# A change to a kernel

A Trainium2 kernel in raw Bass. Each change is traced through the code before it is run; then its result is given, and at the end why.

## The inputs

From the reference program:

~~~python
kernel_name = 'mk_prb_d1_jaxref_r4_4993da'
_drawn_inputs = setup_inputs
def setup_inputs(seed: int=0):
    np.random.seed(seed)
    _w = jnp.asarray
    def _L0_attn_setup():
        import jax, jax.numpy as jnp
        import numpy as np
        EMBED_DIM = 256
        NUM_HEADS = 16
        HEAD_DIM = EMBED_DIM // NUM_HEADS
        LN_EPS = 1e-05
        def _layernorm(x, g, b):
            mu = jnp.mean(x, axis=-1, keepdims=True)
            var = jnp.mean(jnp.square(x - mu), axis=-1, keepdims=True)
            return (x - mu) * jax.lax.rsqrt(var + LN_EPS) * g + b
        key = jax.random.key(seed)
        ks = jax.random.split(key, 5)
        N, L, C = (32, 577, EMBED_DIM)
        x = jax.random.normal(ks[0], (N, L, C), dtype=jnp.float32)
        ln1_g = jnp.ones((C,), dtype=jnp.float32)
        ln1_b = jnp.zeros((C,), dtype=jnp.float32)
        w_in = jax.random.normal(ks[1], (3 * C, C), dtype=jnp.float32) * C ** (-0.5)
        b_in = jax.random.normal(ks[2], (3 * C,), dtype=jnp.float32) * 0.02
        w_out = jax.random.normal(ks[3], (C, C), dtype=jnp.float32) * C ** (-0.5)
        b_out = jax.random.normal(ks[4], (C,), dtype=jnp.float32) * 0.02
        return {'x': x, 'ln1_g': ln1_g, 'ln1_b': ln1_b, 'w_in': w_in, 'b_in': b_in, 'w_out': w_out, 'b_out': b_out}
    _L0_attn_in = _L0_attn_setup()
    def _L0_ffn_setup():
        import jax, jax.numpy as jnp
        import numpy as np
        EMB = 256
        FF = 4 * EMB
        def _ternary(w):
            scale = jnp.maximum(jnp.mean(jnp.abs(w)), 1e-08)
            w_t = jnp.clip(jnp.round(w / scale), -1.0, 1.0)
            return w + jax.lax.stop_gradient(w_t - w)
        key = jax.random.key(seed)
        kx, k1, k2, kb1, kb2 = jax.random.split(key, 5)
        x = jax.random.normal(kx, (4, 512, EMB), dtype=jnp.float32)
        lim1 = 1.0 / np.sqrt(EMB)
        lim2 = 1.0 / np.sqrt(FF)
        W1 = jax.random.uniform(k1, (FF, EMB), jnp.float32, -lim1, lim1)
        b1 = jax.random.uniform(kb1, (FF,), jnp.float32, -lim1, lim1)
        W2 = jax.random.uniform(k2, (EMB, FF), jnp.float32, -lim2, lim2)
        b2 = jax.random.uniform(kb2, (EMB,), jnp.float32, -lim2, lim2)
        return {'x': x, 'W1': W1, 'b1': b1, 'W2': W2, 'b2': b2}
    _L0_ffn_in = _L0_ffn_setup()
    _d = {'L0_attn_x': _L0_attn_in['x'], 'L0_attn_ln1_g': _L0_attn_in['ln1_g'], 'L0_attn_ln1_b': _L0_attn_in['ln1_b'], 'L0_attn_w_in': _L0_attn_in['w_in'], 'L0_attn_b_in': _L0_attn_in['b_in'], 'L0_attn_w_out': _L0_attn_in['w_out'], 'L0_attn_b_out': _L0_attn_in['b_out'], 'L0_ffn_W1': _L0_ffn_in['W1'], 'L0_ffn_b1': _L0_ffn_in['b1'], 'L0_ffn_W2': _L0_ffn_in['W2'], 'L0_ffn_b2': _L0_ffn_in['b2']}
    _x0 = _d['L0_attn_x']
    _d['L0_attn_x'] = jax.random.normal(jax.random.fold_in(jax.random.key(seed), 1), (2, 2048, 256), dtype=_x0.dtype)
    del _x0
    return _d
def setup_inputs(seed=0):
    import zlib
    import numpy as np
    out = dict(_drawn_inputs(seed))
    spreads = {'L0_attn_ln1_g': (1.0, 0.6), 'L0_attn_ln1_b': (0.0, 0.8)}
    factors = {'L0_attn_w_in': 8.0,
     'L0_attn_b_in': 8.0,
     'L0_attn_w_out': 8.0,
     'L0_attn_b_out': 64.0,
     'L0_ffn_b1': 25.32,
     'L0_ffn_b2': 64.0}
    for name, (base, spread) in spreads.items():
        noise = np.random.default_rng([zlib.crc32(name.encode()), seed]).standard_normal(out[name].shape)
        drawn = base * np.exp(spread * noise) if base else spread * noise
        out[name] = jnp.asarray(drawn.astype(out[name].dtype))
    for name, factor in factors.items():
        out[name] = (out[name] * factor).astype(out[name].dtype)
    return out
~~~

## The kernel

This version passes the check below. Parts that the changes do not touch are left out, as marked.

~~~python
from contextlib import ExitStack
import concourse.bass as bass
from concourse import mybir
F32 = mybir.dt.float32
F16 = mybir.dt.float16
I32 = mybir.dt.int32
ALU = mybir.AluOpType
ACT = mybir.ActivationFunctionType
AX = mybir.AxisListType
ds = bass.ds
P = 128
EPS = 1e-5
BANK = 512
ROT = 3
ROWS = 48
KROWS = 50
TILE = 64
TOP = 2.0 ** 12
SHIFT = 2.0 ** 15
EXPONENT = 0x7F800000
XS = 256.0
HTOP = 2.0 ** 14
AHEAD = 2
STEPS = 4
WARM = 16
PERIOD = "BBAPBBAPBBAPBBAP"
def wait(eng, sem, value):
    if not isinstance(value, int) or value > 0:
        eng.wait_ge(sem, value)
def attention_ffn(nc, x, cols, rows, w_qv, w_o, w_1, w_2, ident, out):
    NB, L, C = x.shape
    FF = w_1.shape[1] // (C // P)
    D = 16
    H = C // D
    NH = NB * H
    KC = C // P
    KF = FF // P
    NBLK = L // P
    NCH = L // BANK
    TG = BANK // P
    NT = NB * L // P
    NG = NT // TG
    HC = P // D
    NPER = NBLK // 2
    NA = NBLK * (NCH // 2)
    NE = NBLK * NCH
    W = 2 * BANK
    HALF = BANK // 2
    SCALE = 1.0 / float(D) ** 0.5
# ... lines 50 to 52 left out
    q_dram = nc.dram_tensor("q_parts", (2, C, NB * L), F16, kind="Internal").ap()
    o_dram = nc.dram_tensor("o_heads", (NH, NCH, 2 * D, BANK), F32, kind="Internal").ap()
    r_dram = nc.dram_tensor("o_recip", (NH, NCH, BANK), F32, kind="Internal").ap()
    ctx = ExitStack()
    with ctx:
        def sb(name, shape, dt=F32):
            return ctx.enter_context(nc.sbuf_tensor(name, shape, dt))
        def sem(name):
            return ctx.enter_context(nc.semaphore(name))
# ... lines 62 to 66 left out
        wo = sb("wo", [P, KC, C])
        w1 = sb("w1", [P, KC * FF])
        w2 = sb("w2", [P, KF * C])
        w1t = sb("w1_ternary", [P, KC, FF], F16)
        w2t = sb("w2_ternary", [P, KF, C], F16)
        idf = sb("ident_f32", [P, P])
        idh = sb("ident_f16", [P, P], F16)
        ones = sb("ones", [P, P])
        col = sb("columns", [P, 3 * KC + KF])
        g_col, b_col, bq_col = (col[:, n * KC:(n + 1) * KC] for n in range(3))
        b1_col = col[:, 3 * KC:3 * KC + KF]
        row = sb("rows", [P, 4, C])
        bq_row, bv_row, bo_row, b2_row = (row[:, n, :] for n in range(4))
# ... lines 80 to 85 left out
        expo = sb("minus_half", [P, 2, TG])
# ... lines 87 to 143 left out
        def parts_of(g):
            return hp_last if g == NG - 1 else hp
# ... lines 146 to 148 left out
        qry = [sb(f"qry{i}", [P, L], F16) for i in range(ROT)]
        vst = sb("v_ones", [P, NBLK, 2 * D])
        prob = [w1, w2]
        part_max = [sb(f"part_max{i}", [P, NBLK, 2]) for i in range(2)]
        rise = sb("max_rise", [P, NBLK])
        shift = sb("max_shift", [P, 2, NBLK])
        max_rest = sb("max_rest", [P, NBLK])
        unit = sb("shift_unit", [P, NBLK])
        max_split = sb("max_split", [P, 2, NBLK], F16)
        max_rows = sb("max_rows", [2 * NBLK, P], F16)
        o_sb = sb("o_evacuated", [P, BANK])
        def flat(t):
            return t[:, :, :].rearrange("p a b -> p (a b)")
        def f32(t, n):
            return flat(t).bitcast(F32)[:, n * BANK:(n + 1) * BANK]
        pieces = [(0, H), (H, H + HC), (H + HC, NH - 1)]
# ... lines 165 to 169 left out
        NTILE = NT0 + NCH
        HR = P - D
# ... lines 172 to 178 left out
        def o_parts(g, k):
            if g < NCH:
                return on[KC * g + k]
            return on_rest[g - NCH] if k else on[NT0 + g - NCH]
        ps = ctx.enter_context(nc.psum_tensor("ps", [P, 8 * BANK], F32))
        def bank(b, n=1):
            return ps[:, b * BANK:(b + n) * BANK]
        tr_x = [bank(0), bank(1)]
# ... lines 187 to 192 left out
        b_wq, sum_b1 = pq[1][:, C:C + KC], pq[1][:, C + KC:C + KC + 1]
        pa = [bank(0, 2), bank(2, 2)]
        pb = [bank(4), bank(5), bank(7)]
        pv = bank(6)
        pv_last = [bank(0), bank(6)]
        py = bank(2)
        pb_last = [bank(3), bank(7), bank(4), bank(5)]
        pl = [bank(1)] * (3 * TG - 1) + [bank(0), bank(4), bank(5), bank(7), bank(3)]
        s_id = sem("ident_loaded")
        s_col = sem("columns_loaded")
        s_row = sem("rows_loaded")
        s_wqv = sem("wq_wv_loaded")
        s_wo = sem("wo_loaded")
        s_w = [sem("w1_loaded"), sem("w2_loaded")]
        s_c = sem("ones_done")
        s_pc = sem("pool_constants")
        s_pad = sem("key_units_copied")
        s_x = [sem(f"x_loaded{g}") for g in range(NG)]
        s_idh = sem("ident_f16_done")
        s_abs = sem("q_bound_abs")
        s_qb = sem("q_bound_psum")
        s_sg = sem("sigma_dve")
        s_wa = sem("weight_abs_sums")
        s_wp = sem("weight_scales")
        s_wd = sem("weight_dve")
# ... lines 218 to 237 left out
        s_vd = sem("v_done")
# ... lines 239 to 244 left out
        s_lh = sem("first_half_loaded")
        s_ld = [sem(f"head_loaded{i}") for i in range(ROT)]
        s_a = sem("pass_a")
        s_r = sem("row_max")
        s_m = sem("row_max_pool")
        s_mp = sem("max_split_pool")
        s_mt = sem("max_transposed")
        s_mc = sem("max_copied")
        s_mr = sem("max_rows_in_place")
        s_b = sem("pass_b")
        s_e = sem("exp_done")
        s_vs = sem("v_staged")
        s_pv = sem("pv_done")
        s_o = sem("o_evacuated")
# ... lines 259 to 280 left out
        BETWEEN = (0, 1, 3, 5)
        BETWEEN_LAST = (1, 2, 3, 4, 5, 6)
        ROWS_AT = (2, 1, 1, 0)
        ROWS_AT_LAST = (2, 2, 2, 0)
        EARLY = 6
        HALF_GROUPS = NG // NB // 2
        HALF_STEPS = NBLK // 2
        assert HALF_STEPS + len(BETWEEN) * (NG - 1 - NG // NB) + EARLY + len(BETWEEN_LAST) == NA
        assert HALF_STEPS == len(BETWEEN) * HALF_GROUPS
        FILL = 2
        def row_step(h, a):
            if h:
                return a // 2, a % 2
            if a < HALF_STEPS:
                return a, 0
            if a < 2 * HALF_STEPS:
                return a - HALF_STEPS, 1
            return a // 2, a % 2
        def tile(c):
            return TILE * (c % 2)
        def a_step(eng, h, v, a):
            pair = pa[a % 2]
            wait(eng, s_r, NA * h + a - 1)
            blk, side = row_step(h, a)
            for j in range(2):
                c = 2 * side + j
                r = tile(c)
                mm = eng.matmul(pair[:, j * BANK:(j + 1) * BANK], key[v][r:r + ROWS, blk * P:(blk + 1) * P],
                                qry[v][r:r + ROWS, c * BANK:(c + 1) * BANK], start=True, stop=True)
            mm.then_inc(s_a, 1)
        MAX_AT = 56
        EVAC_AT = 4
        TURNS = NE + 1
        assert ROT * TURNS % len(pb) == 0
        def ring_bank(k, i, last):
            if last:
                return pb_last[i % len(pb_last)]
            return pb[(TURNS * k + i + (i >= MAX_AT)) % len(pb)]
        def max_bank(k):
            return pb[(TURNS * ((k + ROT - 1) % ROT) + MAX_AT) % len(pb)][:, 0:P // 2].bitcast(F16)
        def max_transpose(eng, h, k):
            eng.wait_ge(s_mp, h + 1)
            wait(eng, s_e, NE * (h - 1) + MAX_AT - len(pb) + 1)
            eng.transpose(max_bank(k)[0:2 * NBLK, 0:P], max_split[:, :, :].rearrange("p s k -> p (s k)"), idh[:, :]).then_inc(s_mt, 1)
        def pv_half(eng, h, kb, x):
            whole = kb == 0
            if whole and x == 0:
                return
            if x == 0 or whole:
                eng.wait_ge(s_e, NE * h + NCH * (kb + 1))
                if kb % (NBLK // 2) == 0:
                    eng.wait_ge(s_vs, 2 * h + 1 + kb // (NBLK // 2))
                if kb == 0:
                    wait(eng, s_o, h)
            c0, c1 = (0, BANK) if whole else (x * HALF, (x + 1) * HALF)
            for c in range(NCH):
                mm = eng.matmul(pv[32 * c:32 * c + 2 * D, c0:c1], vst[:, kb, :],
                                prob[kb % 2][:, c * BANK + c0:c * BANK + c1], start=(kb == 0), stop=(kb == NBLK - 1 and x == 1))
            if x:
                mm.then_inc(s_pv, 1)
        def b_chunk(eng, h, v, kb, c):
            i = NCH * kb + c
            if i == 0:
                eng.wait_ge(s_mr, 32 * (h + 1))
            if h == 0 and i == 2:
                eng.wait_ge(s_ra, 2 * NG - 1)
            if i == MAX_AT + len(pb) - 1:
                eng.wait_ge(s_mc, h + 2)
            elif MAX_AT <= i < MAX_AT + len(pb) - 1:
                eng.wait_ge(s_e, NE * h + i - len(pb) + 2)
            else:
                wait(eng, s_e, NE * h + i - len(pb) + 1)
            r = tile(c)
            eng.matmul(ring_bank(v, i, False), key[v][r:r + KROWS, kb * P:(kb + 1) * P],
                       qry[v][r:r + KROWS, c * BANK:(c + 1) * BANK], start=True, stop=True).then_inc(s_b, 1)
        def pe_head(eng, j, k, fill=None):
            h = j * ROT + k
            first = h == 0
            left = NH - 1 - h
            i, kb, x = 0, -1, 0
            for q in range(NPER):
                steps = iter([(1 if q + AHEAD < NPER else 2, STEPS * ((q + AHEAD) % NPER) + n) for n in range(STEPS)])
                for what in PERIOD:
                    if what == "B":
                        if i == MAX_AT:
                            max_transpose(eng, h + 1, (k + 1) % ROT)
                        b_chunk(eng, h, k % ROT, i // NCH, i % NCH)
                        i += 1
                    elif what == "P":
                        if first and kb + x <= 0:
                            for _ in range(FILL):
                                fill()
                        elif kb >= 0:
                            if first and kb == 0:
                                eng.wait_ge(s_ra, 2 * NG)
                            pv_half(eng, h, kb, x)
                        elif not first:
                            pv_half(eng, h - 1, NBLK - 1, x)
                        kb, x = kb + x, 1 - x
                    else:
                        ahead, a = next(steps)
                        if left >= ahead:
                            if a == 0:
                                eng.wait_ge(s_ld[(k + ahead) % ROT], 128 * (j + (k + ahead) // ROT + 1))
                            a_step(eng, h + ahead, (k + ahead) % ROT, a)
        def last_at(n):
            return [m for m in range(NBLK) if min(m // TG * TG + TG + 1 + m % TG, NBLK) == n]
        def last_chunk(eng, i):
            h, v = NH - 1, (NH - 1) % ROT
            kb, c = i % NBLK, i // NBLK
            if i == 0:
                eng.wait_ge(s_mr, 32 * (h + 1))
            eng.wait_ge(s_e, NE * h + i - len(pb_last) + 1)
            r = tile(i)
            eng.matmul(ring_bank(v, i, True), key[v][r:r + KROWS, kb * P:(kb + 1) * P],
                       qry[v][r:r + KROWS, c * BANK:(c + 1) * BANK], start=True, stop=True).then_inc(s_b, 1)
        def pv_block(eng, n):
            h, c, k0 = NH - 1, n // TG, n % TG * NCH
            eng.wait_ge(s_e, NE * h + NCH * (n + 1))
            if n == 0 or n == 2:
                eng.wait_ge(s_vs, 2 * h + 1 + n // 2)
            if k0 == 0 and c:
                eng.wait_ge(s_o, h + c - 1)
            for j in range(NCH):
                mm = eng.matmul(pv_last[c % 2][32 * j:32 * j + 2 * D, :], vst[:, k0 + j, :],
                                prob[n % 2][:, j * BANK:(j + 1) * BANK], start=(k0 == 0), stop=(k0 == NBLK - NCH))
            mm.then_inc(s_pv, 1)
        def project(eng, n, j):
            g, t = n // 2, 2 * (n % 2) + j
            if j == 0:
# ... lines 411 to 414 left out
                else:
                    eng.wait_ge(s_on, 3 * (NT0 + g - NCH + 1))
                    eng.wait_ge(s_kn, g - NCH + 1)
                wait(eng, s_yd, n)
            terms = [(k, a, b) for k in range(KC) for a, b in ((0, 0), (1, 0), (0, 1))]
            for m, (k, a, b) in enumerate(terms):
# ... lines 421 to 425 left out
        def project_last(eng, m):
            c, t = m // TG, m % TG
            eng.wait_ge(s_o, NH + c)
            if m < 3 * TG - 1:
                wait(eng, s_ld2, m)
            eng.matmul(pl[m][:, 0:C + 1], o_last[c % 2][:, t * P:(t + 1) * P], wl[:, :], start=True, stop=True).then_inc(s_yl, 1)
        def pe_last(eng):
# ... lines 433 to 447 left out
                project(eng, n, 1)
                if n < NBLK - 1:
                    for m in last_at(n):
                        project_last(eng, m)
            for m in last_at(NBLK)[1:]:
                project_last(eng, m)
        NPC = 4
        block = ctx.enter_context(nc.Block())
        @block.sync
        def _(sp):
            def load_x(g):
                sp.dma_start(resid[:, g * TG:(g + 1) * TG, :], x_v[g]).then_inc(s_x[g], 16)
            load_x(0)
# ... lines 461 to 464 left out
            for g in range(2, NG):
                load_x(g)
            sp.wait_ge(s_pc, NPC)
            pads = [(k, r) for k in key for r in (ROWS, TILE + ROWS)]
            for k, r in pads[1:]:
                sp.dma_start(k[r:r + 2, :], key[0][ROWS:KROWS, :]).then_inc(s_pad, 16)
            sp.wait_ge(s_wz, 1)
            sp.wait_ge(s_sg, 8)
# ... lines 473 to 475 left out
            def store_q(g):
                sp.wait_ge(s_q2, KC * (g + 1))
                for k in range(KC):
                    sp.dma_start(q_dram[:, k * P:(k + 1) * P, g * BANK:(g + 1) * BANK].rearrange("s p n -> p s n"),
                                 qp[:, k, :, :]).then_inc(s_qs, 16)
            def load_columns(h, v, c0, n, s):
                b, hh = h // H, h % H
                src = q_dram[:, ds(hh * D, D), ds(b * L + c0, n)]
                k, q = key[v][:, c0:c0 + n], qry[v][:, c0:c0 + n]
                for r in (0, TILE):
                    sp.dma_start(k[r:r + 2 * D, :], src).then_inc(s, 16)
                    sp.dma_start(k[r + 2 * D:r + 3 * D, :], src[0]).then_inc(s, 16)
                    sp.dma_start(q[r:r + 2 * D, :], src[0:1].to_broadcast((2, D, n))).then_inc(s, 16)
                    sp.dma_start(q[r + 2 * D:r + 3 * D, :], src[1]).then_inc(s, 16)
            def load_head(h, v):
                load_columns(h, v, 0, L, s_ld[v])
            def max_rows_in(h, v):
                sp.wait_ge(s_mc, h + 1)
                for r in (0, TILE):
                    sp.dma_start(qry[v][r + ROWS:r + KROWS, :].rearrange("s (k p) -> s k p", p=P), max_rows[:, :]).then_inc(s_mr, 16)
            def store_o(h):
                sp.wait_ge(s_o, h + 1)
                sp.dma_start(o_dram[h].rearrange("c r n -> (c r) n"), o_sb[:, :]).then_inc(s_os, 16)
            sp.wait_ge(s_pad, 16 * (2 * ROT - 1))
            for g in range(HALF_GROUPS):
                store_q(g)
# ... lines 502 to 514 left out
            def sums_in(n):
                h0, h1 = pieces[n]
                sp.wait_ge(s_os, 16 * h1)
                sp.dma_start(sums[n], o_dram[h0:h1, :, D, :].rearrange("h c n -> (h c) n")).then_inc(s_sl, 16)
            def recip_out(n):
                h0, h1 = pieces[n]
                sp.wait_ge(s_rc, n + 1)
                sp.dma_start(r_dram[h0:h1].rearrange("h c n -> (h c) n"), rsum[n]).then_inc(s_rw, 16)
            def load_pair(j):
                sp.wait_ge(s_rw, 16 if KC * j < NT0 else 32)
                wait(sp, s_on, 3 * 2 * (j - 1))
                for n in range(2 * j, 2 * j + 2):
                    h0, c = (n % KC * HC, n // KC) if n < NT0 else (H, n - NT0)
                    sp.dma_start(o_tile[n % 4], o_dram[h0:h0 + HC, c, 0:D, :]).then_inc(s_ol[j % 2], 16)
                    sp.dma_start(r_tile[n % 4],
                                 r_dram[h0:h0 + HC, c:c + 1, :].to_broadcast((HC, D, BANK))).then_inc(s_ol[j % 2], 16)
            def load_rest(j, t, src):
                sp.dma_start(t, src).then_inc(s_kl[j], 16)
            PIECE_AT = {H + 1: 0, H + HC + 1: 1}
            PAIR_AT = {H + 4 + j: j for j in range(NT0 // 2)}
            PAIR_AT.update({H + HC + 4 + j: NT0 // 2 + j for j in range((NTILE - NT0) // 2)})
            for h in range(1, NH):
                if h + 2 < NH:
                    sp.wait_ge(s_b, NE * h)
                    load_head(h + 2, (h + 2) % ROT)
                store_o(h - 1)
# ... lines 541 to 556 left out
            for g in range(NG):
                rows = [(0, TG)] if g + 1 < NG else [(t, t + 1) for t in range(TG)]
                sp.wait_ge(s_yd, 2 * (g + 1))
                for t0, t1 in rows:
                    wait(sp, s_ld2, TG * (g - NCH) + t1 if g >= NCH else 0)
                    sp.dma_start(out_v[g][:, t0:t1, :], resid[:, g * TG + t0:g * TG + t1, :]).then_inc(s_out, 16)
            sp.wait_ge(s_out, 16 * (NG - 1 + TG))
        @block.gpsimd
        def _(pool):
            sets = [(expo[:, :, :], -0.5), (vst[:, :, :], 1.0), (unit[:, :], -1.0 / SHIFT),
                    (key[0][TILE // 2:TILE, :], SHIFT)]
            for n, (dst, value) in enumerate(sets):
                pool.memset(dst, value).then_inc(s_pc, 1)
                pool.wait_ge(s_pc, n + 1)
            pool.memset(wl[:, :], 0.0).then_inc(s_wz, 1)
            def rsqrt(g):
                pool.wait_ge(s_ln, 4 * g + 3)
                pool.tensor_tensor(rstd[:, :, :], veps[:, :, :], expo[:, :, :], ALU.pow).then_inc(s_rs, 1)
            def replicate(g):
                pool.wait_ge(s_fc, 2 * (g + 1))
                wait(pool, s_ft, g)
                pool.tensor_copy(f_rep[:, :, :], f_col[:, g % 2, :].unsqueeze(2).to_broadcast((P, TG, P))).then_inc(s_fp, 1)
            rsqrt(0)
# ... lines 580 to 585 left out
            def add_bias(g):
                pool.wait_ge(s_ra, 2 * (g + 1))
                for t in range(g * TG, (g + 1) * TG):
                    last = pool.tensor_tensor(resid[:, t, :], resid[:, t, :], bias_row[:, :], ALU.add)
                last.then_inc(s_xb, 1)
            def stage(h, n):
                b, hh = h // H, h % H
                k0 = n * NBLK // 2
                pool.tensor_copy(vst[:, k0:k0 + NBLK // 2, 0:D],
                                 v_all[:, ds(b * NBLK + k0, NBLK // 2), ds(hh * D, D)]).then_inc(s_vs, 1)
            def split_max(h):
                low, high = part_max[h % 2][:, :, 0], part_max[h % 2][:, :, 1]
                pool.wait_ge(s_r, NA * (h + 1))
                pool.tensor_tensor(rise[:, :], high, low, ALU.subtract).then_inc(s_m, 1)
                pool.tensor_tensor(shift[:, 0, :], low, unit[:, :], ALU.mult).then_inc(s_m, 1)
                pool.wait_ge(s_m, 4 * h + 1)
                pool.tensor_scalar(shift[:, 1, :], rise[:, :], 0.0, -1.0 / SHIFT, ALU.max, ALU.mult).then_inc(s_m, 1)
                pool.wait_ge(s_m, 4 * h + 3)
                wait(pool, s_mt, h)
                pool.tensor_tensor(max_split[:, 0, :], shift[:, 0, :], shift[:, 1, :], ALU.add)
                pool.tensor_tensor(max_rest[:, :], shift[:, 0, :], shift[:, 1, :], ALU.add).then_inc(s_m, 1)
                pool.wait_ge(s_m, 4 * h + 4)
                pool.tensor_tensor(max_split[:, 1, :], max_rest[:, :], max_split[:, 0, :], ALU.subtract).then_inc(s_mp, 1)
            pool.wait_ge(s_vd, 2 * NG // NB)
            stage(0, 0)
            stage(0, 1)
            split_max(0)
            pool.wait_ge(s_row, 17)
            for g in range(NG):
                add_bias(g)
            pool.wait_ge(s_vd, 2 * NG)
            def normalise(j):
                pool.wait_ge(s_ol[j % 2], 64 * (j // 2 + 1))
                for n in range(2 * j, 2 * j + 2):
                    o = o_tile[n % 4]
                    pool.tensor_tensor(o, o, r_tile[n % 4], ALU.mult).then_inc(s_on, 1)
                    pool.wait_ge(s_on, 3 * n + 1)
                    pool.tensor_copy(on[n][:, 0, :], o).then_inc(s_on, 1)
                    pool.wait_ge(s_on, 3 * n + 2)
                    pool.tensor_tensor(on[n][:, 1, :], o, on[n][:, 0, :], ALU.subtract).then_inc(s_on, 1)
            PAIR_AT = {H + 5 + j: j for j in range(NT0 // 2)}
# ... lines 627 to 636 left out
        def _(dve):
            dve.memset(ones[:, :], 1.0).then_inc(s_c, 1)
            def ternary(j, src, dst):
                n = 4 * j
                dve.wait_ge(s_wp, j + 1)
                dve.tensor_scalar(thr[:, j:j + 1], total[j], 1.0 / (FF * C), 1e-8,
                                  ALU.mult, ALU.max).then_inc(s_wd, 1)
                dve.wait_ge(s_wd, n + 1)
                dve.tensor_scalar(half[:, j:j + 1], thr[:, j:j + 1], 0.5, None, ALU.mult)
                dve.tensor_scalar(nhalf[:, j:j + 1], thr[:, j:j + 1], -0.5, None, ALU.mult).then_inc(s_wd, 1)
                dve.wait_ge(s_wd, n + 2)
                dve.tensor_scalar(below, src[:, :], nhalf[:, j:j + 1], None, ALU.is_lt).then_inc(s_wd, 1)
                dve.wait_ge(s_wd, n + 3)
                dve.scalar_tensor_tensor(out=dst[:, :, :].rearrange("p k n -> p (k n)"), in0=src[:, :],
                                         scalar=half[:, j:j + 1], in1=below, op0=ALU.is_gt,
                                         op1=ALU.subtract).then_inc(s_wd, 1)
            def stats_of(g):
                x = resid[:, g * TG:(g + 1) * TG, :]
                dve.wait_ge(s_x[g], 16)
                for t in range(TG):
                    last = dve.bn_stats(stats[:, t, :], x[:, t, :])
                last.then_inc(s_ln, 1)
                dve.wait_ge(s_ln, 4 * g + 1)
                dve.memset(carrier[:, :], 0.0)
# ... lines 661 to 667 left out
            def norm(g):
                x = resid[:, g * TG:(g + 1) * TG, :]
                wait(dve, s_tr, g)
                dve.wait_ge(s_rs, g + 1)
                dve.tensor_tensor(f_root[:, :], veps[:, 0, :], rstd[:, 0, :], ALU.mult).then_inc(s_fc, 1)
                for t in range(TG):
                    last = dve.tensor_scalar(xn[:, t, :], x[:, t, :], mv[:, t, 0:1], rstd[:, 0, t:t + 1],
                                             ALU.subtract, ALU.mult)
                last.then_inc(s_ln, 1)
                dve.wait_ge(s_fc, 2 * g + 1)
                wait(dve, s_fp, g - 1)
                dve.scalar_tensor_tensor(out=f_col[:, g % 2, :], in0=f_root[:, :], scalar=1.0 / XS, in1=rstd[:, 1, :],
                                         op0=ALU.mult, op1=ALU.mult).then_inc(s_fc, 1)
            def second_parts(g):
                dve.wait_ge(s_tr, g + 1)
                for k in range(KC):
                    dve.wait_ge(s_x1, KC * g + k + 1)
                    dve.scalar_tensor_tensor(out=x2[:, k, :], in0=tr_x[k], scalar=XS, in1=x1[:, k, :],
                                             op0=ALU.mult, op1=ALU.subtract).then_inc(s_x2, 1)
            def q_split(g):
                dve.wait_ge(s_fr, g + 1)
                for k in range(KC):
                    dve.wait_ge(s_q, KC * g + k + 1)
                    dve.tensor_tensor(qt[:, k, :], pq[k], f_row[:, :], ALU.mult).then_inc(s_qf, 1)
                wait(dve, s_qs, 16 * KC * g)
                for k in range(KC):
                    dve.wait_ge(s_qa, KC * g + k + 1)
                    dve.scalar_tensor_tensor(out=qp[:, k, 1, :], in0=qt[:, k, :], scalar=sbq_col[:, k:k + 1], in1=qp[:, k, 0, :],
                                             op0=ALU.add, op1=ALU.subtract).then_inc(s_q2, 1)
            def value(g, j):
                dve.wait_ge(s_v, 2 * g + j + 1)
                for t in range(2):
                    last = dve.scalar_tensor_tensor(out=v_all[:, g * TG + 2 * j + t, :], in0=pq[j][:, t * C:(t + 1) * C],
                                                    scalar=f_col[:, g % 2, 2 * j + t:2 * j + t + 1], in1=bvs[:, :],
                                                    op0=ALU.mult, op1=ALU.add)
                last.then_inc(s_vd, 1)
            def add_ffn(g, j):
                r = resid[:, g * TG + 2 * j:g * TG + 2 * j + 2, :]
                dve.wait_ge(s_f, 2 * g + (j + 1 if g < NG - 1 else 2 - j))
                dve.scalar_tensor_tensor(out=r, in0=pf[j].rearrange("p (t c) -> p t c", c=C), scalar=hu[:, 0:1], in1=r,
                                         op0=ALU.mult, op1=ALU.add).then_inc(s_ra, 1)
            def reach_of_q():
                dve.wait_ge(s_abs, 1)
                dve.tensor_tensor(reach[:, :], gabs[:, :], babs[:, :], ALU.add).then_inc(s_sg, 1)
                dve.wait_ge(s_sg, 1)
                for k in range(KC):
                    dve.tensor_scalar(b_rep[:, k, :], ones[:, :], b_col[:, k:k + 1], None, ALU.mult)
                    last = dve.tensor_scalar(reach_rep[:, k, :], ones[:, :], reach[:, k:k + 1], None, ALU.mult)
                last.then_inc(s_sg, 1)
# ... lines 717 to 746 left out
            def out_scale():
                dve.wait_ge(s_ob, 1)
                dve.tensor_reduce(obound[:, :], bound_o, AX.X, ALU.max).then_inc(s_od, 1)
                dve.wait_ge(s_od, 1)
                dve.tensor_scalar(obound[:, :], obound[:, :], 2.0 ** -40, 2.0 ** 60, ALU.max, ALU.min).then_inc(s_od, 1)
                dve.wait_ge(s_od, 2)
                dve.tensor_scalar(ofloor[:, :].bitcast(I32), obound[:, :].bitcast(I32), EXPONENT, None,
                                  ALU.bitwise_and).then_inc(s_od, 1)
                dve.wait_ge(s_od, 3)
                dve.reciprocal(oinv[:, :], ofloor[:, :])
                dve.tensor_scalar(yun[:, :], ofloor[:, :], vun[:, 0:1], 1.0 / HTOP, ALU.mult, ALU.mult).then_inc(s_od, 1)
                dve.wait_ge(s_od, 4)
                dve.tensor_scalar(osc[:, :], oinv[:, :], HTOP, None, ALU.mult).then_inc(s_od, 1)
            def results(g, rows=None):
                for i in range(KF // 2):
                    if rows:
                        rows((ROWS_AT_LAST if g == NG - 1 else ROWS_AT)[i])
                    if i == KF // 2 - 1:
                        value(g, 0)
                    dve.wait_ge(s_h1, KF // 2 * g + i + 1)
                    if g == 0 and i == 0:
                        dve.wait_ge(s_wd, 8)
                    part = [p[:, 2 * i:2 * i + 2, :] for p in parts_of(g)]
                    dve.scalar_tensor_tensor(out=part[1], in0=hid[:, 2 * i:2 * i + 2, :], scalar=hs[:, 0:1], in1=part[0],
                                             op0=ALU.mult, op1=ALU.subtract).then_inc(s_h2, 1)
            def max_step(h, a):
                if a == 0:
                    wait(dve, s_m, 4 * (h - 1))
                dve.wait_ge(s_a, NA * h + a + 1)
                blk, side = row_step(h, a)
                dve.tensor_reduce(part_max[h % 2][:, blk, side:side + 1], pa[a % 2], AX.X, ALU.max).then_inc(s_r, 1)
# ... lines 778 to 784 left out
            ternary(0, w1, w1t)
            stats_of(1)
            dve.wait_ge(s_wvs, KC + 1)
            dve.tensor_tensor(wvp[:, 1, :, :], wvs, wvp[:, 0, :, :], ALU.subtract).then_inc(s_wvp, 1)
            q_split(0)
            norm(1)
            dve.wait_ge(s_id, 16)
            dve.tensor_copy(idh[:, :], idf[:, :]).then_inc(s_idh, 1)
            ternary(1, w2, w2t)
            out_scale()
            results(0)
            steps = iter([(0, a) for a in range(NA)] + [(1, a) for a in range(STEPS * AHEAD)])
            def first_rows(n):
                for _ in range(n):
                    max_step(*next(steps))
# ... lines 800 to 824 left out
            def recip(n):
                dve.wait_ge(s_sl, 16 * (n + 1))
                dve.reciprocal(rsum[n], sums[n]).then_inc(s_rc, 1)
# ... lines 828 to 834 left out
            def add_y(n, lasts):
                r = resid[:, 2 * n:2 * n + 2, :]
                dve.wait_ge(s_y, n + 1)
                dve.wait_ge(s_xb, n // 2 + 1)
                wait(dve, s_ld2, lasts)
                dve.scalar_tensor_tensor(out=r, in0=py.rearrange("p (t c) -> p t c", c=C), scalar=yun[:, 0:1], in1=r,
                                         op0=ALU.mult, op1=ALU.add).then_inc(s_yd, 1)
            def normalise_rest(j):
                o = o_rest[j]
                dve.wait_ge(s_kl[j], 32)
                dve.wait_ge(s_on, 3 * NTILE)
                dve.tensor_tensor(o, o, r_rest[j], ALU.mult).then_inc(s_kp, 1)
                dve.wait_ge(s_kp, 2 * j + 1)
                dve.tensor_copy(on_rest[j][:, 0, :], o).then_inc(s_kp, 1)
                dve.wait_ge(s_kp, 2 * j + 2)
                dve.tensor_tensor(on_rest[j][:, 1, :], o, on_rest[j][:, 0, :], ALU.subtract).then_inc(s_kn, 1)
            def add_last(m, adds):
                dve.wait_ge(s_yl, m + 1)
                dve.reciprocal(r_last[:, m:m + 1], pl[m][:, C:C + 1]).then_inc(s_lr, 1)
                dve.wait_ge(s_lr, m + 1)
                dve.wait_ge(s_yd, adds)
                r = resid[:, NT // NB + m, :]
                dve.scalar_tensor_tensor(out=r, in0=pl[m][:, 0:C], scalar=r_last[:, m:m + 1], in1=r,
                                         op0=ALU.mult, op1=ALU.add).then_inc(s_ld2, 1)
            lasts = 0
            for n in range(NBLK):
                if n == NBLK - 1:
                    for m in last_at(n) + last_at(NBLK)[:1]:
                        add_last(m, n)
                        lasts += 1
                add_y(n, lasts)
                if n == 2:
                    recip(2)
                if NCH <= n < 2 * NCH:
                    normalise_rest(n - NCH)
                if n < NBLK - 1:
                    for m in last_at(n):
                        add_last(m, n + 1)
                        lasts += 1
            for m in last_at(NBLK)[1:]:
                add_last(m, NBLK)
        @block.scalar
        def _(act):
            act.dma_start(idf[:, :], ident).then_inc(s_id, 16)
            act.dma_start(col[:, :], cols).then_inc(s_col, 16)
            act.dma_start(w1[:, :], w_1).then_inc(s_w[0], 16)
# ... lines 881 to 883 left out
            def abs_sum(j, w):
                act.wait_ge(s_w[j], 16)
                act.activation(hid[:, KF // 2 * j:KF // 2 * (j + 1), :].rearrange("p f n -> p (f n)"), w[:, :], ACT.Abs,
                               accum_out=wabs[:, j:j + 1]).then_inc(s_wa, 1)
# ... lines 888 to 898 left out
            def scaled(w, col, out, part, s):
                for k in range(KC):
                    act.activation(out[:, k, :], w[:, k, :], ACT.Identity, scale=col[:, k:k + 1]).then_inc(s, 1)
                act.wait_ge(s, KC)
                act.activation(part[:, 0, :, :], out, ACT.Copy).then_inc(s, 1)
            def factor_rows(g):
                act.wait_ge(s_ft, g + 1)
                wait(act, s_qf, KC * g)
                act.activation(f_row[:, :], tr_f, ACT.Copy).then_inc(s_fr, 1)
            def group(g, first):
                act.wait_ge(s_tr, g + 1)
                wait(act, s_h, KF * g)
                wait(act, s_v, 2 * g)
                for k in range(KC):
                    act.activation(x1[:, k, :], tr_x[k], ACT.Copy, scale=XS).then_inc(s_x1, 1)
                if first:
                    act.wait_ge(s_sg, 8)
# ... lines 916 to 921 left out
                else:
                    factor_rows(g)
                    if g == 1:
# ... lines 925 to 927 left out
                        act.wait_ge(s_ow, KC)
                        act.activation(wop[:, 0, :, :], wos, ACT.Copy).then_inc(s_ow, 1)
                    act.wait_ge(s_q2, KC * g)
                    act.wait_ge(s_qs, 16 * KC * g)
                for k in range(KC):
                    act.wait_ge(s_qf, KC * g + k + 1)
                    act.activation(qp[:, k, 0, :], qt[:, k, :], ACT.Identity, bias=sbq_col[:, k:k + 1]).then_inc(s_qa, 1)
                wait(act, s_h2, KF // 2 * g)
                for f in range(KF):
                    act.wait_ge(s_h, KF * g + f + 1)
# ... lines 938 to 945 left out
            for g in range(1, NG):
                group(g, False)
            def evacuate(h):
                act.wait_ge(s_pv, NBLK * (h + 1))
                wait(act, s_os, 16 * h)
                act.activation(o_sb[:, :], pv, ACT.Copy).then_inc(s_o, 1)
            def copy_max(h, k):
                act.wait_ge(s_mt, h + 1)
                wait(act, s_mr, 32 * h)
                act.activation(max_rows[:, :], max_bank(k)[0:2 * NBLK, 0:P], ACT.Copy).then_inc(s_mc, 1)
            def evacuate_last(c):
                act.wait_ge(s_pv, NBLK * (NH - 1) + TG * (c + 1))
                wait(act, s_yl, TG * (c - 1))
                act.activation(o_last[c % 2], pv_last[c % 2], ACT.Copy).then_inc(s_o, 1)
            def head(h, k, first=False, last=False):
                for i in range(NE):
                    kb, c = i // NCH, i % NCH
                    act.wait_ge(s_b, NE * h + i + 1)
                    if c == 0 and not (first and kb < 2):
                        act.wait_ge(s_pv, NBLK * h + kb - 1)
                    act.activation(prob[kb % 2][:, c * BANK:(c + 1) * BANK], ring_bank(k, i, last), ACT.Exp,
                                   scale=exp_scale).then_inc(s_e, 1)
                    if i == EVAC_AT and not first:
                        evacuate(h - 1)
                    if i == MAX_AT - 1 and not last:
                        copy_max(h + 1, (k + 1) % ROT)
                    if last and c == NCH - 1 and kb % TG == 0 and kb:
                        evacuate_last(kb // TG - 1)
            exp_scale = act.alloc_register("exp_scale")
            act.reg_load(exp_scale, esc[0:1, 0:1].bitcast(I32))
            copy_max(0, 0)
            head(0, 0, first=True)
            for h in range(1, NH):
                head(h, h % ROT, last=h == NH - 1)
            evacuate_last(TG - 1)
        @block.tensor
        def _(pe):
            def down_products(g, passes):
                for tiles in passes:
                    for f in range(KF):
                        if len(tiles) > 1 and f % 2 == 0:
                            pe.wait_ge(s_h2, KF // 2 * g + f // 2 + 1)
                        for t in tiles:
                            for i in range(2):
                                mm = pe.matmul(pf[t // 2][:, (t % 2) * C:(t % 2 + 1) * C], parts_of(g)[i][:, f, t * P:(t + 1) * P],
                                               w2t[:, f, :], start=(f == 0 and i == 0), stop=(f == KF - 1 and i == 1))
                            if f == KF - 1 and t % 2:
                                mm.then_inc(s_f, 1)
                            yield t, f
            def ffn_down(g, between=None):
                pe.wait_ge(s_g, KF * (g + 1))
                for t, f in down_products(g, ((0, 2), (1,), (3,))):
                    if between and t % 2 and f % 2:
                        between()
            def abs_total(j):
                pe.wait_ge(s_wa, j + 1)
                pe.matmul(total[j], ones[:, :], wabs[:, j:j + 1], start=True, stop=True).then_inc(s_wp, 1)
            def part_products(out, rows, cols, n):
                terms = [(k, i, j) for k in range(KC) for i, j in ((0, 0), (0, 1), (1, 0))]
                for m, (k, i, j) in enumerate(terms):
                    mm = pe.matmul(out, rows(k, i, j), cols(k, i, j), start=(m == 0), stop=(m == len(terms) - 1))
                return mm
            xp = (x1, x2)
            def values(g, j):
                if g == 0:
                    pe.wait_ge(s_wvp, 1)
                pe.wait_ge(s_qf, KC * g + j + 1)
                for t in range(2 * j, 2 * j + 2):
                    mm = part_products(pq[j][:, (t % 2) * C:(t % 2 + 1) * C],
                                       lambda k, i, n: xp[n][:, k, t * P:(t + 1) * P],
                                       lambda k, i, n: wvp[:, i, k, :], C)
                mm.then_inc(s_v, 1)
            def factor_transposes(g):
                pe.wait_ge(s_fp, g + 1)
                wait(pe, s_fr, g)
                for t in range(TG):
                    mm = pe.transpose(tr_f[:, t * P:(t + 1) * P], f_rep[:, t, :], idf[:, :])
                mm.then_inc(s_ft, 1)
            def step_count(g):
                return len(BETWEEN) * (min(max(0, g - HALF_GROUPS), HALF_GROUPS) + max(0, g - NG // NB))
            def group(g, between=None, between_down=None):
                pe.wait_ge(s_ln, 4 * g + 4)
                wait(pe, s_x2, KC * g)
                if g == 1:
                    pe.wait_ge(s_wd, 5)
# ... lines 1031 to 1086 left out
            pe.matmul(sum_b1, ones[:, :], b1abs[:, KF:KF + 1], start=True, stop=True).then_inc(s_qb, 1)
            pe.wait_ge(s_id, 16)
            group(0)
            steps = iter([(0, a) for a in range(NA)] + [(1, a) for a in range(STEPS * AHEAD)])
            def first_a():
                h, a = next(steps, (None, None))
                if h is None:
                    return
                if h == 0 and a == 0:
                    pe.wait_ge(s_lh, 128)
                elif a == (HALF_STEPS if h == 0 else 0):
                    pe.wait_ge(s_ld[h], 128)
                a_step(pe, h, h, a)
            def first_a_early(calls=iter(range(TG * KF // 4))):
                n = next(calls)
                if n == 0:
                    pe.wait_ge(s_x2, KC * NG)
                    pe.wait_ge(s_fr, NG)
                if n < EARLY:
                    first_a()
            for g in range(1, NG - 1):
                if g == NG // NB:
                    pe.wait_ge(s_pad, 16 * (2 * ROT - 1))
                group(g, first_a if g >= HALF_GROUPS else None)
            group(NG - 1, first_a, first_a_early)
            values(NG - 1, 1)
            pe.wait_ge(s_g, KF * NG)
            last_down = down_products(NG - 1, ((2, 0), (3,), (1,)))
            for n in range(TG * KF - 3 * FILL):
                next(last_down)
                if n % 3 == 2:
                    first_a()
                if n == 9:
                    pe.wait_ge(s_idh, 1)
                    pe.wait_ge(s_vd, 2 * NG - 1)
                    max_transpose(pe, 0, 0)
            pe.wait_ge(s_vd, 2 * NG)
            pe_head(pe, 0, 0, lambda: next(last_down))
            for h in range(1, NH - 1):
                pe_head(pe, h // ROT, h % ROT)
            pe_last(pe)
def kernel(L0_attn_x, L0_attn_ln1_g, L0_attn_ln1_b, L0_attn_w_in, L0_attn_b_in, L0_attn_w_out, L0_attn_b_out,
# ... lines 1129 to 1133 left out
    def array(a):
        return np.ascontiguousarray(np.asarray(a))
    def columns(v):
        return array(np.asarray(v).reshape(-1, P).T)
    w_in, b_in = np.asarray(L0_attn_w_in), np.asarray(L0_attn_b_in)
    def by_rows(w):
        return array(np.asarray(w).T.reshape(-1, P, w.shape[0]).transpose(1, 0, 2).reshape(P, -1))
# ... lines 1141 to 1149 left out
    args = [nc.dram_tensor(f"in_{n}", a.shape, mybir.dt.from_np(a.dtype), kind="ExternalInput").ap()
            for n, a in arrays.items()]
    out = nc.dram_tensor("out", tuple(L0_attn_x.shape), F32, kind="ExternalOutput").ap()
# ... lines 1153 to 1156 left out
~~~

## The check

Each version is built for the chip and then run in the instruction-level simulator with its race detector on. The run must end, and the outputs must be finite and agree with the reference within bounds. A version can fail by a data race, a semaphore race, a deadlock, NaN or inf, wrong values, a read of memory that it has not written, or a refusal by the build. The simulator fills memory that was never written with NaN and refuses most reads of bytes that still belong to an earlier tile.

## Change 1, to the kernel above

~~~diff
--- before.py
+++ after.py
@@ -70,7 +70,6 @@
         w1t = sb("w1_ternary", [P, KC, FF], F16)
         w2t = sb("w2_ternary", [P, KF, C], F16)
         idf = sb("ident_f32", [P, P])
-        idh = sb("ident_f16", [P, P], F16)
         ones = sb("ones", [P, P])
         col = sb("columns", [P, 3 * KC + KF])
         g_col, b_col, bq_col = (col[:, n * KC:(n + 1) * KC] for n in range(3))
@@ -154,8 +153,8 @@
         shift = sb("max_shift", [P, 2, NBLK])
         max_rest = sb("max_rest", [P, NBLK])
         unit = sb("shift_unit", [P, NBLK])
-        max_split = sb("max_split", [P, 2, NBLK], F16)
-        max_rows = sb("max_rows", [2 * NBLK, P], F16)
+        max_split = sb("max_split", [P, P // NBLK, NBLK], F16)
+        max_rows = sb("max_rows", [P, 1, P], F16)
         o_sb = sb("o_evacuated", [P, BANK])
         def flat(t):
             return t[:, :, :].rearrange("p a b -> p (a b)")
@@ -208,7 +207,6 @@
         s_pc = sem("pool_constants")
         s_pad = sem("key_units_copied")
         s_x = [sem(f"x_loaded{g}") for g in range(NG)]
-        s_idh = sem("ident_f16_done")
         s_abs = sem("q_bound_abs")
         s_qb = sem("q_bound_psum")
         s_sg = sem("sigma_dve")
@@ -248,8 +246,7 @@
         s_r = sem("row_max")
         s_m = sem("row_max_pool")
         s_mp = sem("max_split_pool")
-        s_mt = sem("max_transposed")
-        s_mc = sem("max_copied")
+        s_mt = sem("max_squares_transposed")
         s_mr = sem("max_rows_in_place")
         s_b = sem("pass_b")
         s_e = sem("exp_done")
@@ -308,20 +305,14 @@
                 mm = eng.matmul(pair[:, j * BANK:(j + 1) * BANK], key[v][r:r + ROWS, blk * P:(blk + 1) * P],
                                 qry[v][r:r + ROWS, c * BANK:(c + 1) * BANK], start=True, stop=True)
             mm.then_inc(s_a, 1)
-        MAX_AT = 56
         EVAC_AT = 4
-        TURNS = NE + 1
+        REST_AT = 6
+        TURNS = NE
         assert ROT * TURNS % len(pb) == 0
         def ring_bank(k, i, last):
             if last:
                 return pb_last[i % len(pb_last)]
-            return pb[(TURNS * k + i + (i >= MAX_AT)) % len(pb)]
-        def max_bank(k):
-            return pb[(TURNS * ((k + ROT - 1) % ROT) + MAX_AT) % len(pb)][:, 0:P // 2].bitcast(F16)
-        def max_transpose(eng, h, k):
-            eng.wait_ge(s_mp, h + 1)
-            wait(eng, s_e, NE * (h - 1) + MAX_AT - len(pb) + 1)
-            eng.transpose(max_bank(k)[0:2 * NBLK, 0:P], max_split[:, :, :].rearrange("p s k -> p (s k)"), idh[:, :]).then_inc(s_mt, 1)
+            return pb[(TURNS * k + i) % len(pb)]
         def pv_half(eng, h, kb, x):
             whole = kb == 0
             if whole and x == 0:
@@ -344,12 +335,7 @@
                 eng.wait_ge(s_mr, 32 * (h + 1))
             if h == 0 and i == 2:
                 eng.wait_ge(s_ra, 2 * NG - 1)
-            if i == MAX_AT + len(pb) - 1:
-                eng.wait_ge(s_mc, h + 2)
-            elif MAX_AT <= i < MAX_AT + len(pb) - 1:
-                eng.wait_ge(s_e, NE * h + i - len(pb) + 2)
-            else:
-                wait(eng, s_e, NE * h + i - len(pb) + 1)
+            wait(eng, s_e, NE * h + i - len(pb) + 1)
             r = tile(c)
             eng.matmul(ring_bank(v, i, False), key[v][r:r + KROWS, kb * P:(kb + 1) * P],
                        qry[v][r:r + KROWS, c * BANK:(c + 1) * BANK], start=True, stop=True).then_inc(s_b, 1)
@@ -362,8 +348,6 @@
                 steps = iter([(1 if q + AHEAD < NPER else 2, STEPS * ((q + AHEAD) % NPER) + n) for n in range(STEPS)])
                 for what in PERIOD:
                     if what == "B":
-                        if i == MAX_AT:
-                            max_transpose(eng, h + 1, (k + 1) % ROT)
                         b_chunk(eng, h, k % ROT, i // NCH, i % NCH)
                         i += 1
                     elif what == "P":
@@ -451,7 +435,7 @@
                         project_last(eng, m)
             for m in last_at(NBLK)[1:]:
                 project_last(eng, m)
-        NPC = 4
+        NPC = 5
         block = ctx.enter_context(nc.Block())
         @block.sync
         def _(sp):
@@ -490,9 +474,12 @@
             def load_head(h, v):
                 load_columns(h, v, 0, L, s_ld[v])
             def max_rows_in(h, v):
-                sp.wait_ge(s_mc, h + 1)
+                sp.wait_ge(s_mp, h + 1)
+                wait(sp, s_mr, 32 * h)
+                sp.dma_start_transpose(max_rows[:, :, :], max_split[:, :, :].rearrange("p s k -> p (s k)")).then_inc(s_mt, 16)
+                sp.wait_ge(s_mt, 16 * (h + 1))
                 for r in (0, TILE):
-                    sp.dma_start(qry[v][r + ROWS:r + KROWS, :].rearrange("s (k p) -> s k p", p=P), max_rows[:, :]).then_inc(s_mr, 16)
+                    sp.dma_start(qry[v][r + ROWS:r + KROWS, :].rearrange("s (k p) -> s k p", p=P), max_rows[0:2 * NBLK, 0, :]).then_inc(s_mr, 16)
             def store_o(h):
                 sp.wait_ge(s_o, h + 1)
                 sp.dma_start(o_dram[h].rearrange("c r n -> (c r) n"), o_sb[:, :]).then_inc(s_os, 16)
@@ -563,7 +550,7 @@
             sp.wait_ge(s_out, 16 * (NG - 1 + TG))
         @block.gpsimd
         def _(pool):
-            sets = [(expo[:, :, :], -0.5), (vst[:, :, :], 1.0), (unit[:, :], -1.0 / SHIFT),
+            sets = [(expo[:, :, :], -0.5), (vst[:, :, :], 1.0), (unit[:, :], -1.0 / SHIFT), (max_split[:, :, :], 0.0),
                     (key[0][TILE // 2:TILE, :], SHIFT)]
             for n, (dst, value) in enumerate(sets):
                 pool.memset(dst, value).then_inc(s_pc, 1)
@@ -601,7 +588,7 @@
                 pool.wait_ge(s_m, 4 * h + 1)
                 pool.tensor_scalar(shift[:, 1, :], rise[:, :], 0.0, -1.0 / SHIFT, ALU.max, ALU.mult).then_inc(s_m, 1)
                 pool.wait_ge(s_m, 4 * h + 3)
-                wait(pool, s_mt, h)
+                wait(pool, s_mt, 16 * h)
                 pool.tensor_tensor(max_split[:, 0, :], shift[:, 0, :], shift[:, 1, :], ALU.add)
                 pool.tensor_tensor(max_rest[:, :], shift[:, 0, :], shift[:, 1, :], ALU.add).then_inc(s_m, 1)
                 pool.wait_ge(s_m, 4 * h + 4)
@@ -788,8 +775,6 @@
             dve.tensor_tensor(wvp[:, 1, :, :], wvs, wvp[:, 0, :, :], ALU.subtract).then_inc(s_wvp, 1)
             q_split(0)
             norm(1)
-            dve.wait_ge(s_id, 16)
-            dve.tensor_copy(idh[:, :], idf[:, :]).then_inc(s_idh, 1)
             ternary(1, w2, w2t)
             out_scale()
             results(0)
@@ -865,8 +850,8 @@
                 add_y(n, lasts)
                 if n == 2:
                     recip(2)
-                if NCH <= n < 2 * NCH:
-                    normalise_rest(n - NCH)
+                if REST_AT <= n < REST_AT + NCH:
+                    normalise_rest(n - REST_AT)
                 if n < NBLK - 1:
                     for m in last_at(n):
                         add_last(m, n + 1)
@@ -949,10 +934,6 @@
                 act.wait_ge(s_pv, NBLK * (h + 1))
                 wait(act, s_os, 16 * h)
                 act.activation(o_sb[:, :], pv, ACT.Copy).then_inc(s_o, 1)
-            def copy_max(h, k):
-                act.wait_ge(s_mt, h + 1)
-                wait(act, s_mr, 32 * h)
-                act.activation(max_rows[:, :], max_bank(k)[0:2 * NBLK, 0:P], ACT.Copy).then_inc(s_mc, 1)
             def evacuate_last(c):
                 act.wait_ge(s_pv, NBLK * (NH - 1) + TG * (c + 1))
                 wait(act, s_yl, TG * (c - 1))
@@ -967,13 +948,10 @@
                                    scale=exp_scale).then_inc(s_e, 1)
                     if i == EVAC_AT and not first:
                         evacuate(h - 1)
-                    if i == MAX_AT - 1 and not last:
-                        copy_max(h + 1, (k + 1) % ROT)
                     if last and c == NCH - 1 and kb % TG == 0 and kb:
                         evacuate_last(kb // TG - 1)
             exp_scale = act.alloc_register("exp_scale")
             act.reg_load(exp_scale, esc[0:1, 0:1].bitcast(I32))
-            copy_max(0, 0)
             head(0, 0, first=True)
             for h in range(1, NH):
                 head(h, h % ROT, last=h == NH - 1)
@@ -1116,10 +1094,6 @@
                 next(last_down)
                 if n % 3 == 2:
                     first_a()
-                if n == 9:
-                    pe.wait_ge(s_idh, 1)
-                    pe.wait_ge(s_vd, 2 * NG - 1)
-                    max_transpose(pe, 0, 0)
             pe.wait_ge(s_vd, 2 * NG)
             pe_head(pe, 0, 0, lambda: next(last_down))
             for h in range(1, NH - 1):
~~~

### Trace

**1. Hunks in order.**
- `idh` and `s_idh` are removed.
- `max_split` becomes [128, 8, 16] F16 and `max_rows` becomes [128, 1, 128] F16.
- `s_mt` is renamed and `s_mc` is removed.
- `MAX_AT`, `max_bank` and `max_transpose` are removed. `TURNS` goes from 65 to 64, and `ring_bank` loses `(i >= MAX_AT)`.
- `b_chunk` keeps only the general wait on `s_e`. `pe_head` loses the transpose.
- `NPC` becomes 5, with a memset of `max_split` to zero.
- `max_rows_in` transposes by DMA. `split_max` waits `s_mt` at 16 * h.
- DVE loses the copy into `idh`. `normalise_rest` moves to n = 6..9.
- ACT loses `copy_max`. PE loses its waits on `s_idh` and `s_vd` at n == 9.

Constants: L = 2048, NBLK = 16, NCH = 4, NE = 64, NH = 32, NA = 32, ROT = 3.

**2. Is the DMA transpose legal and fully fed?** The source is 128 partitions by 8 * 16 = 128 F16 elements, and the destination is 128 by 1 by 128 F16 in SBUF. The Trainium skill's DMA page asks for HWDGE, a 2-byte dtype, an SBUF destination, a partition count that is a multiple of 16 and 32-byte alignment. SP, F16 and 128 partitions meet the first four. Addresses are not printed, so alignment cannot be computed. Slices 2..7 of `max_split` are zeroed by the Pool memset, followed by `pool.wait_ge(s_pc, n + 1)`. Slices 0 and 1 are written before `s_mp`. No byte of the source is unwritten. Row 16*s + k of the result holds `max_split[:, s, k]`, so `max_rows[0:2 * NBLK, 0, :]` holds the old 32 rows. How the builder treats the middle dimension of size 1 cannot be settled here.

That page warns of two transposing streams in flight together. The printed code issues DMA transposes from SP only, and each is waited out by `sp.wait_ge(s_mt, 16 * (h + 1))`.

**3. Are the new handshakes ordered?** For h = 0, SP waits `s_mp` 1, transposes, waits `s_mt` 16, and issues two DMAs that bring `s_mr` to 32. For h = 1 it waits `s_mr` 32 before overwriting `max_rows`, and Pool waits `s_mt` 16 before overwriting `max_split`. For h = 31 the values are `s_mp` 32, `s_mr` 992 and `s_mt` 512. Only one transpose is in flight per threshold, so other increments cannot meet the `s_mt` wait. The two `s_mr` DMAs are counted together at 32, and the next pair is issued only after the previous total. No semaphore race appears.

**4. Can `qry[v]` rows 48..49 be overwritten while head h-3 reads them?** `s_mp` h+1 needs `s_r` NA*(h+1), hence the A steps of head h, hence its `load_head`. That load follows `sp.wait_ge(s_b, NE * h)` in loop h-2, which means head h-3 has finished pass B. Closed.

**5. Is there a new cycle?** Pool's split of head h needs the transpose of h-1, which needs only the earlier `s_mp`. A steps of h+1 finish in period q = 5 of head h, and nothing in head h's pass B waits for `s_mr` of h+1. The calls to `max_rows_in` are left out; the printed dependencies form no cycle.

**6. Removed waits at startup.** The old transpose used bank 4 and therefore waited for `s_vd` 2*NG-1. `pe.wait_ge(s_vd, 2 * NG)` still stands before `pe_head`, and chunk 2 on bank 7 keeps its `s_ra` wait. `NPC = 5` matches five memsets, and the key pad is the last of them. Closed for the printed consumers.

**7. The ring inside ordinary heads.** `pb` is banks 4, 5, 7.
- Head 0: chunk 0 uses index 0, and chunk 63 uses 63 % 3 = 0, bank 4.
- Head 1: chunk 0 uses 64 % 3 = 1, bank 5.
- Head 2: it starts at 128 % 3 = 2 and ends at 191 % 3 = 2.
- Head 3: it starts at 0.

A chunk with global index n reuses the bank of n-3, and the wait `NE * h + i - 2` is exactly the completion of exp n-3. The middle chunks 56..58 need no special case now. Closed for heads 0 to 30.

**8. Does the handover to the last head still match?** The last head uses `pb_last = [bank(3), bank(7), bank(4), bank(5)]`, which the diff does not alter. `last_chunk` waits for `s_e` at `NE * h + i - len(pb_last) + 1`, so 64*31 + i - 3.

Old rotation, head 30 with k = 0: chunks 61, 62, 63 had indices 62, 63, 64, so banks 7, 4, 5. Last-head chunk 1 on bank 7 waited for 1982 exps, which includes chunk 61 of head 30 (the 1982nd). Chunk 2 on bank 4 waited for 1983, and chunk 3 on bank 5 for 1984. All three fitted exactly.

New rotation: chunks 61, 62, 63 have indices 61, 62, 63, so banks 5, 7, 4. Last-head chunk 1 writes bank 7 after only 1982 exps. The reader of bank 7 is now chunk 62, whose exp is number 1983. Chunk 2 writes bank 4 after 1983, but its reader is chunk 63, exp number 1984. Both waits are one short. Chunk 3 on bank 5 is still covered.

**9. Does anything else order those accesses?** Chunk 0 of the last head waits for `s_mr` 32*32. That chain runs through `s_mp` and `s_r` and does not include exps 62 or 63 of head 30. SP's earlier `s_b` and `s_o` waits do not cover them either. PE's own order does not cover ACT's reads. A PV step of head 30 with kb = 15 would wait for `s_e` 1984. In `pe_head` the corresponding P comes after two B chunks. The opening of `pe_last` is left out, so whether that PV precedes chunk 1 is not visible. If it keeps the B, B, then P shape, chunk 1 is issued with no cover.

The conflict is a TensorE write against a ScalarE read of bank 7. The Trainium skill's PSUM page calls two engines in one bank and quadrant at once a collision, even at different addresses.

**10. The moved `normalise_rest`.** `project` for n = 8 needs `s_kn` 1, supplied at DVE n = 6. n = 10, 12, 14 need 2, 3, 4, supplied at n = 7, 8, 9. The `add_y` steps before them need earlier projections, Pool's `s_xb` adds and DVE's own earlier `s_ld2` adds. No cycle. Removing `copy_max` drops the accesses to `max_bank` and `max_rows`, now replaced by the DMA, and with them ACT's waits on `s_mt` and `s_mr` and its `s_mc` signal.

**11. Weighing.** The transpose path and its semaphores hold by the printed lines, apart from the builder's view of the shapes. The fault found is the unchanged `pb_last` after the ring's phase moved by one. `last_chunk` 1 may overwrite bank 7 while ACT still reads chunk 62 of head 30, and chunk 2 repeats this on bank 4. Only an unseen early PV wait in `pe_last` could hide it. The expected first failure is a PSUM data race at the start of the last head.

Verdict before the run: it fails with a data race (chance of passing: 17 in 100).

### Result

The version failed with a data race.

~~~text
PsumBankConflict: PSUM bank conflict (core 0): PE WRITE(ps) and the earlier Activation READ(ps) both use PSUM bank 7, partitions 0-31, and nothing orders them: the earlier instruction is Activation instruction #2173 and engine PE is only synchronized with Activation instructions through #2172.
Prior Instruction I-9052 : ACT Activation wait:S[pass_b]>=1983 out=[dt.float32@w2_set+1024:[[2048, 128], [1, 512]]] in=[dt.float32@ps_set+3584:[[4096, 128], [1, 512]], 0, R[Activation_exp_scale], 0] func=ActivationFunctionType.Exp  update:S[exp_done]++1
Current Instruction I-22121 :  PE Matmult wait:S[exp_done]>=1982 out=[dt.float32@ps_set+3584:[[4096, 128], [1, 512]]] in=[dt.float16@qry1_set+131072:[[2048, 50], [1, 512]], dt.float16@key1_set+131200:[[2048, 50], [1, 128]]] start_tensor_calc=True stop_tensor_calc=True tile_size=(64, 128) tile_position=(64, 0)  update:S[pass_b]++1
~~~

## Trying a fix

Steps 8 and 9 found this. The Activation, waiting for `pass_b` 1983, is exp 62 of head 30; the Matmult, waiting for `exp_done` 1982, is chunk 1. Bank 7 needs 1983. Reordering `pb_last` to banks 3, 5, 7, 4 matches existing waits and also mends chunk 2.

~~~diff
--- before.py
+++ after.py
@@ -196,5 +196,5 @@
         pv_last = [bank(0), bank(6)]
         py = bank(2)
-        pb_last = [bank(3), bank(7), bank(4), bank(5)]
+        pb_last = [bank(3), bank(5), bank(7), bank(4)]
         pl = [bank(1)] * (3 * TG - 1) + [bank(0), bank(4), bank(5), bank(7), bank(3)]
         s_id = sem("ident_loaded")
~~~

Chunks 1, 2 and 3 now take banks 5, 7 and 4 after exps 1982, 1983 and 1984, exactly their last readers in head 30. The final entries of `pl` reuse these banks only after `s_o` 35, behind every exp, so their order need not change. No count or space changes. The remaining risk is a fault in the left-out tail or around the moved `normalise_rest`. Chance of passing: 85 in 100.

The patched version passed the check.

The pass confirms that matching the banks of `pb_last` to the existing waits orders the handover, though the patched version was not run on a chip. The patch cures the fault, adds no wait and gives up no overlap and no part of the change. The wait of chunk 2 now covers the last reader of its bank as well. The transpose path and the moved `normalise_rest` passed only together with the rest, and no run tested either alone.

## Why change 1 failed

The code's own wait count decides: a bank may be rewritten only after the exp that last read it. Before the change, the extra ring slot kept `pb_last` in phase with those waits. A chip is exposed too: the PSUM page of the Trainium skill says that such a collision raises `PSUM_COLLISION` and can return wrong data, and the matmul could also overwrite scores not yet read.

The trace in hindsight. Step 8 decided it and holds. Step 9 rested on the left-out opening of `pe_last`; the message settles that doubt for chunk 1, since PE is synchronized with Activation only through the instruction before the reader. Steps 2 and 5 left open the builder's view of the transpose shapes and the left-out calls to `max_rows_in`; the pass of the patched version settles both for the check, but not for a chip. Step 11 says that chunk 2 repeats the race. Its own wait was one short, but whether it raced rests on the left-out opening of `pe_last`: if that keeps the B, B, P shape of step 9, the P waits for `s_e` 1984 before chunk 2 is issued and covers it. No message showed a race there, and in the patched version that chunk uses bank 7 after 1983 exps.

To carry over. When a change shifts the phase of a rotation over buffers, here by dropping one turn per head from the ring of PSUM banks, recompute which buffers its last uses occupy and match each against the first waits of any separate list that takes over, here `pb_last`.
